# A change to a kernel

A Trainium2 kernel in raw Bass for eight cores. Each change is traced through the code before it is run; then its result is given, and at the end why.

## The inputs

From the reference program:

~~~python
kernel_name = 'mk_seq_preln_d1_jaxref_1024_be196f'
def setup_inputs(seed: int = 0):
    np.random.seed(seed)
    _w = jnp.asarray
    def _L0_attn_setup():
        import jax, jax.numpy as jnp
        import numpy as np
        B, T, E = (2, 2048, 1024)
        H, DH = (16, 64)
        DKV = 256
        DR = 32
        def _rope(x):
            d = x.shape[-1]
            t = x.shape[-2]
            half = d // 2
            inv = 1.0 / 10000.0 ** (jnp.arange(half, dtype=jnp.float32) / half)
            ang = jnp.arange(t, dtype=jnp.float32)[:, None] * inv[None, :]
            cos, sin = (jnp.cos(ang), jnp.sin(ang))
            x1, x2 = (x[..., :half], x[..., half:])
            return jnp.concatenate([x1 * cos - x2 * sin, x2 * cos + x1 * sin], axis=-1)
        key = jax.random.key(seed)
        ks = jax.random.split(key, 9)
        s = 0.02
        return {'x': jax.random.normal(ks[0], (B, T, E), dtype=jnp.float32), 'Wq': jax.random.normal(ks[1], (E, H * DH), dtype=jnp.float32) * s, 'Wqr': jax.random.normal(ks[2], (E, H * DR), dtype=jnp.float32) * s, 'Wkr': jax.random.normal(ks[3], (E, DR), dtype=jnp.float32) * s, 'Wkvd': jax.random.normal(ks[4], (E, DKV), dtype=jnp.float32) * s, 'Wku': jax.random.normal(ks[5], (DKV, H * DH), dtype=jnp.float32) * s, 'Wvu': jax.random.normal(ks[6], (DKV, H * DH), dtype=jnp.float32) * s, 'Wo': jax.random.normal(ks[7], (E, E), dtype=jnp.float32) * s, 'lobo_log': jnp.zeros((H,), dtype=jnp.float32)}
    _L0_attn_in = _L0_attn_setup()
    def _L0_ffn_setup():
        import jax, jax.numpy as jnp
        import numpy as np
        HIDDEN = 1024
        INNER = 4096
        def _weight_quant(w):
            scale = 1.0 / jnp.clip(jnp.mean(jnp.abs(w)), 1e-05)
            wq = jnp.clip(jnp.round(w * scale), -1.0, 1.0) / scale
            return w + jax.lax.stop_gradient(wq - w)
        def _act_quant(x):
            scale = 127.0 / jnp.clip(jnp.max(jnp.abs(x), axis=-1, keepdims=True), 1e-05)
            xq = jnp.clip(jnp.round(x * scale), -128.0, 127.0) / scale
            return x + jax.lax.stop_gradient(xq - x)
        def _bitlinear(x, w):
            return jnp.einsum('bsi,oi->bso', _act_quant(x), _weight_quant(w))
        key = jax.random.key(seed)
        k0, k1, k2, k3 = jax.random.split(key, 4)
        x = jax.random.normal(k0, (4, 2048, HIDDEN), dtype=jnp.float32)
        w_gate = jax.random.normal(k1, (INNER, HIDDEN), dtype=jnp.float32) / np.sqrt(HIDDEN)
        w_up = jax.random.normal(k2, (INNER, HIDDEN), dtype=jnp.float32) / np.sqrt(HIDDEN)
        w_down = jax.random.normal(k3, (HIDDEN, INNER), dtype=jnp.float32) / np.sqrt(INNER)
        return {'x': x, 'w_gate': w_gate, 'w_up': w_up, 'w_down': w_down}
    _L0_ffn_in = _L0_ffn_setup()
    _d = {
        "L0_attn_x": _L0_attn_in["x"],
        "L0_attn_Wq": _L0_attn_in["Wq"],
        "L0_attn_Wqr": _L0_attn_in["Wqr"],
        "L0_attn_Wkr": _L0_attn_in["Wkr"],
        "L0_attn_Wkvd": _L0_attn_in["Wkvd"],
        "L0_attn_Wku": _L0_attn_in["Wku"],
        "L0_attn_Wvu": _L0_attn_in["Wvu"],
        "L0_attn_Wo": _L0_attn_in["Wo"],
        "L0_attn_lobo_log": _L0_attn_in["lobo_log"],
        "L0_ffn_w_gate": _L0_ffn_in["w_gate"],
        "L0_ffn_w_up": _L0_ffn_in["w_up"],
        "L0_ffn_w_down": _L0_ffn_in["w_down"],
    }
    _x0 = _d["L0_attn_x"]
    _d["L0_attn_x"] = jax.random.normal(jax.random.fold_in(jax.random.key(seed), 1), (16, 2048, 1024), dtype=_x0.dtype)
    del _x0
    return _d
~~~

## The kernel

This version passes the check below. Parts that the changes do not touch are left out, as marked.

~~~python
import math
from contextlib import ExitStack
import numpy as np
import ml_dtypes
import concourse.bass as bass
import concourse.mybir as mybir
from concourse.bass_utils import run_bass_kernel_spmd
F32 = mybir.dt.float32
BF16 = mybir.dt.bfloat16
FP8 = mybir.dt.float8e4
U32 = mybir.dt.uint32
AF = mybir.ActivationFunctionType
ALU = mybir.AluOpType
AX = mybir.AxisListType
NCORE = 8
SEQ = 2
T = 2048
E = 1024
H, DH, DR, DKV = 16, 64, 32, 256
INNER = 4096
NST = 16
NTILE = SEQ * NST
NPAIR = H // 2
SCALE = 1.0 / math.sqrt(DH + DR)
EPS = 1e-5
NEG = -1.0e30
MAGIC = 1.5 * 2.0 ** 23
def host_constants():
# ... lines 29 to 42 left out
    c["c_tabk"] = np.concatenate(
        [np.tile(cos, (4, 1)), np.tile(sin, (4, 1))],
        axis=1).astype(np.float32)
    return c
def build_program():
# ... lines 48 to 51 left out
    def din(name, shape, dtype):
        d[name] = nc.dram_tensor(name, shape, dtype, kind="ExternalInput").ap()
    def dscr(name, shape, dtype):
        return nc.dram_tensor(name, shape, dtype, kind="Internal").ap()
# ... lines 56 to 71 left out
    out_d = nc.dram_tensor("out", [SEQ, T, E], F32, kind="ExternalOutput").ap()
# ... lines 73 to 75 left out
    def sb(name, shape, dtype, scope=ctx):
        return scope.enter_context(nc.sbuf_tensor(name, shape, dtype))
    def pst(name, shape, dtype, scope=ctx):
        return scope.enter_context(nc.psum_tensor(name, shape, dtype))
    def sem(name):
        return ctx.enter_context(nc.semaphore(name))
    def sems(name, n):
        return [sem("%s%d" % (name, b)) for b in range(n)]
    def need(eng, s, n):
        if n > 0:
            eng.wait_ge(s, n)
    class Own:
        def __init__(self, name):
            self.s = sem(name)
            self.n = 0
        def count(self, inst):
            self.n += 1
            return inst.then_inc(self.s, 1)
        def settle(self, eng):
            if self.n:
                eng.wait_ge(self.s, self.n)
# ... lines 97 to 111 left out
        def _(sync):
            for name, buf in (("c_ident", c_ident), ("c_mask", c_mask),
                              ("c_onesf", c_onesf), ("lobo4", lb4)):
                sync.dma_start(out=buf[:], in_=d[name]).then_inc(const_in, 16)
            sync.wait_ge(const_in, 16 * 4)
        @blk.scalar
        def _(scalar):
            scalar.wait_ge(const_in, 16 * 4)
            scalar.activation(out=c4[:], in_=lb4[:],
                              func=AF.Exp).then_inc(lobo_exp, 1)
        @blk.vector
        def _(vector):
            vown.count(vector.memset(epsc[:], EPS))
    att = ExitStack()
    hT = sb("hT", [128, 8 * T], BF16, att)
    V = sb("V", [128, NST * E], BF16, att)
# ... lines 128 to 134 left out
    QT = [[sb("QT%d%d" % (b, h), [128, T], BF16, att) for h in range(2)]
          for b in range(2)]
    KT = [[sb("KT%d%d" % (b, h), [128, T], BF16, att) for h in range(2)]
          for b in range(2)]
    tabq = sb("tabq", [128, T], F32, att)
    S = pst("S", [128, 4096], F32, att)
# ... lines 141 to 156 left out
    def q_matmuls(tensor, ps, P, hd, c):
        for k in range(8):
            a = 256 * k + 128 * hd
            mm = tensor.matmul(
                out=ps[:, 0:512], lhsT=wqb[P % 2][:, a:a + 128],
                rhs=hT[:, T * k + 512 * c:T * k + 512 * (c + 1)],
                start=(k == 0), stop=(k == 7))
        return mm
    def k_matmuls(tensor, ps, p, hd, c):
        for k in range(2):
            a = E * k + 64 * (2 * p + hd)
            mm = tensor.matmul(
                out=ps[0:64, 0:512], lhsT=wku[:, a:a + 64],
                rhs=latT[:, T * k + 512 * c:T * k + 512 * (c + 1)],
                start=(k == 0), stop=(k == 1))
        return mm
    def q_evict(vector, ps, P, hd, c):
        vector.tensor_tensor(QT[P % 2][hd][:, 512 * c:512 * (c + 1)],
                             ps[:, 0:512], tabq[:, 512 * c:512 * (c + 1)],
                             ALU.mult).then_inc(q_ev, 1)
    def k_evict(scalar, ps, P, hd, c):
        scalar.copy(out=KT[P % 2][hd][0:64, 512 * c:512 * (c + 1)],
                    in_=ps[0:64, 0:512]).then_inc(k_ev, 1)
    def load_wq(sync, P):
        p = P % NPAIR
        sync.dma_start(
            out=wq32[:].rearrange("p (k n) -> p k n", k=8),
            in_=d["wqp"].rearrange("(k p) n -> p k n", p=128)[
                :, :, 256 * p:256 * (p + 1)]).then_inc(wq_in, 16)
    def stage_prologue(s):
        sc = ExitStack()
        xb = [sb("xb%d_%d" % (s, b), [128, E], F32, sc) for b in range(3)]
        hb = [sb("hb%d_%d" % (s, b), [128, E], BF16, sc) for b in range(2)]
        tabk = sb("tabk%d" % s, [128, 2 * T], F32, sc)
        kra = sb("kra%d" % s, [128, 512], F32, sc)
# ... lines 192 to 202 left out
        with nc.Block() as blk:
            @blk.sync
            def _(sync):
                def load_x(i):
                    sync.dma_start(
                        out=xb[i % 3][:],
                        in_=d["x"][s, 128 * i:128 * i + 128, :]).then_inc(
                            a_x_in[i % 3], 16)
# ... lines 211 to 227 left out
                for i in range(NST):
                    I = NST * s + i
# ... lines 230 to 236 left out
                    if i == 4:
                        sync.wait_ge(wq_bf, P0 + 1)
                        load_wq(sync, P0 + 1)
                    if s == 0 and 6 <= i < 14:
                        k = i - 6
                        need(sync, a_wo, k - 1)
                        sync.dma_start(
                            out=wo32[k % 2][:],
                            in_=d["wo"][128 * k:128 * k + 128, :]).then_inc(
                                a_wo_in[k % 2], 16)
                    if s == 0 and 8 <= i:
                        k = i - 8
                        sync.wait_ge(a_wo, k + 1)
# ... lines 250 to 276 left out
            def _(vector):
                def stats(i):
                    I = NST * s + i
                    vector.wait_ge(a_x_in[i % 3],
                                   16 * ((6 if i % 3 == 0 else 5) * s
                                         + i // 3 + 1))
                    for f in range(2):
# ... lines 284 to 292 left out
                def hidden(i):
                    I = NST * s + i
                    vector.wait_ge(a_std, I + 1)
                    vown.count(vector.reciprocal(rs[:, i:i + 1],
                                                 sd[:, i:i + 1]))
                    vown.settle(vector)
                    need(vector, a_hT[i % 2], 16 * (I // 2))
                    vector.tensor_scalar(
                        out=hb[i % 2][:], in0=xb[i % 3][:],
                        scalar1=mv[:, 2 * i:2 * i + 1],
                        scalar2=rs[:, i:i + 1], op0=ALU.subtract,
                        op1=ALU.mult).then_inc(a_h, 1)
                def rope(c):
                    g = 4 * s + c
                    if c == 0:
                        vector.wait_ge(a_w_in[5], 16 * (s + 1))
                    vector.wait_ge(a_kr_ps, g + 1)
                    vown.count(vector.tensor_tensor(
                        kra[64:128, :], S[64:128, 1024:1536],
                        tabk[64:128, 512 * c:512 * (c + 1)], ALU.mult))
                    vector.tensor_tensor(
                        krb[64:128, :], S[64:128, 1536:2048],
                        tabk[64:128, T + 512 * c:T + 512 * (c + 1)],
                        ALU.mult).then_inc(a_kr, 1)
                    vown.settle(vector)
                    vector.wait_ge(a_kr, g + 1)
                    vector.tensor_tensor(
                        KT[0][0][64:128, 512 * c:512 * (c + 1)],
                        kra[64:128, :], krb[64:128, :],
                        ALU.add).then_inc(a_krd, 1)
                    vector.wait_ge(a_krd, g + 1)
                    for b, h in ((0, 1), (1, 0), (1, 1)):
                        vown.count(vector.tensor_copy(
                            out=KT[b][h][64:128, 512 * c:512 * (c + 1)],
                            in_=KT[0][0][64:128, 512 * c:512 * (c + 1)]))
                stats(0)
                for i in range(1, NST):
                    stats(i)
                    hidden(i - 1)
                    if i in (8, 12):
                        rope(i // 4 - 2)
                hidden(NST - 1)
                for c in (2, 3):
                    rope(c)
                if s == 0:
                    vector.wait_ge(a_tab, 16)
                for m in range(8):
                    c, hd = divmod(m, 2)
                    vector.wait_ge(q_ps, 8 * P0 + m + 1)
                    q_evict(vector, S[:, 3584:4096], P0, hd, c)
                if s == 1:
                    vector.wait_ge(w_sum, 1)
                    vown.count(vector.tensor_scalar(
                        out=mw[:, 0:3], in0=S[:, 0:3],
                        scalar1=1.0 / (INNER * E), scalar2=EPS, op0=ALU.mult,
                        op1=ALU.max))
                    vown.settle(vector)
                    vector.reciprocal(sw[:, 0:3], mw[:, 0:3]).then_inc(
                        w_mean, 1)
            @blk.scalar
            def _(scalar):
                def roots(c):
                    for i in range(4 * c, 4 * c + 4):
                        scalar.wait_ge(a_st, NST * s + i + 1)
                        scalar.activation(
                            out=sd[:, i:i + 1], in_=mv[:, 2 * i + 1:2 * i + 2],
                            func=AF.Sqrt, bias=epsc[:, 0:1]).then_inc(
                                a_std, 1)
                def evict(c):
                    g = 4 * s + c
                    scalar.wait_ge(a_lat_ps, g + 1)
                    scalar.copy(
                        out=latT3[:, :, 512 * c:512 * (c + 1)],
                        in_=S[:, 0:1024].rearrange("p (k t) -> p k t", k=2)
                    ).then_inc(a_lat, 1)
                    for i in range(4 * c, 4 * c + 4):
                        scalar.wait_ge(a_v_ps, NST * s + i + 1)
                        scalar.copy(out=V[:, E * i:E * (i + 1)],
                                    in_=S[:, 2048:3072]).then_inc(a_v, 1)
                if s == 0:
                    scalar.wait_ge(vown.s, 1)
                roots(0)
                roots(1)
                evict(0)
                roots(2)
                evict(1)
                roots(3)
                evict(2)
                evict(3)
                for m in range(8):
                    c, hd = divmod(m, 2)
                    scalar.wait_ge(k_ps, 8 * P0 + m + 1)
                    k_evict(scalar, S[:, 3072:3584], P0, hd, c)
            @blk.tensor
            def _(tensor):
                for c in range(4):
                    g = 4 * s + c
                    for b in range(2):
                        tensor.wait_ge(a_hT[b], 16 * (8 * s + 2 * c + 2))
                    if s == 0 and c == 0:
                        tensor.wait_ge(a_w, 4)
                    need(tensor, a_lat, g)
                    for m in range(2):
                        for k in range(8):
                            mm = tensor.matmul(
                                out=S[:, 512 * m:512 * (m + 1)],
                                lhsT=wkvd[:, DKV * k + 128 * m:
                                          DKV * k + 128 * (m + 1)],
                                rhs=hT[:, T * k + 512 * c:
                                       T * k + 512 * (c + 1)],
                                start=(k == 0), stop=(k == 7))
                    mm.then_inc(a_lat_ps, 1)
                    need(tensor, a_kr, g)
                    for m in range(2):
                        for k in range(8):
                            mm = tensor.matmul(
                                out=S[64:128, 1024 + 512 * m:
                                      1536 + 512 * m],
                                lhsT=wkr2[:, 128 * k + 64 * m:
                                          128 * k + 64 * (m + 1)],
                                rhs=hT[:, T * k + 512 * c:
                                       T * k + 512 * (c + 1)],
                                start=(k == 0), stop=(k == 7))
                    mm.then_inc(a_kr_ps, 1)
                    tensor.wait_ge(a_lat, g + 1)
                    for i in range(4 * c, 4 * c + 4):
                        need(tensor, a_v, NST * s + i)
                        for k in range(2):
                            for n in range(2):
                                mm = tensor.matmul(
                                    out=S[:, 2048 + 512 * n:
                                          2048 + 512 * (n + 1)],
                                    lhsT=latT[:, T * k + 128 * i:
                                              T * k + 128 * i + 128],
                                    rhs=wvu[:, E * k + 512 * n:
                                            E * k + 512 * (n + 1)],
                                    start=(k == 0), stop=(k == 1))
                        mm.then_inc(a_v_ps, 1)
                tensor.wait_ge(wq_bf, P0 + 1)
                for m in range(8):
                    c, hd = divmod(m, 2)
                    need(tensor, k_ev, 8 * P0 + m)
                    k_matmuls(tensor, S[:, 3072:3584], 0, hd,
                              c).then_inc(k_ps, 1)
                    need(tensor, q_ev, 8 * P0 + m)
                    q_matmuls(tensor, S[:, 3584:4096], P0, hd, c).then_inc(
                        q_ps, 1)
                if s == 1:
                    tensor.wait_ge(w_row, 3)
                    tensor.matmul(out=S[:, 0:3], lhsT=c_onesf[:],
                                  rhs=prow[:, 0:3], start=True,
                                  stop=True).then_inc(w_sum, 1)
        sc.close()
    NG = 64
    class Unit:
        pass
    units, kq_slot, pv_slot = [], {}, {}
    ring = 0
    npiece = 0
    for Gg in range(SEQ * (NG + 2)):
        sq, Gl = divmod(Gg, NG + 2)
        if Gl == 0:
            hold = [(), (), (), ()]
        for n4 in range(4):
            if Gl < NG:
                u = Unit()
                u.P = NPAIR * sq + Gl // 8
                u.n = 4 * (Gl % 8) + n4
                u.hd, u.r = n4 // 2, 1 - n4 % 2
                u.i = 15 - Gl % 8 if u.r else Gl % 8
                u.ki = 128 * (u.i + 1)
                u.pieces = []
                for col in range(0, u.ki, 1024):
                    npiece += 1
                    u.pieces.append((ring, col, min(1024, u.ki - col),
                                     hold[ring], npiece))
                    hold[ring] = (("exp", npiece),)
                    ring = (ring + 1) % 4
                u.last = npiece
                units.append(u)
            if n4 == 1 and Gl >= 2:
                g = NG * sq + Gl - 2
                pv_slot[g] = (ring, hold[ring])
                hold[ring] = (("at", g + 1),)
                ring = (ring + 1) % 4
            if n4 == 3 and Gl < NG - 8:
                m = 8 * (NPAIR * sq + Gl // 8 + 1) + Gl % 8
                kq_slot[m] = (ring, hold[ring])
                hold[ring] = (("q", m + 1), ("k", m + 1))
                ring = (ring + 1) % 4
    s_ps, s_nm, s_exp = sem("scores_ps"), sem("s_negmax"), sem("s_exp")
    p_T = sems("p_transposed", 4)
    pv_ps = sem("pv_ps")
    d_sum, d_rec, d_hl = sem("den_sum"), sem("den_rec"), sem("den_hilo")
    r_ps, r_sb = sem("r_ps"), sem("r_sb")
    at_sb, at_out = sem("at_sb"), sems("at_out", 2)
    w_in, w_pos, w_abs = sems("w_abs_in", 4), sem("w_pos"), sem("w_abs")
    t_in, t_c, t_q, t_out = (sems("t_in", 4), sem("t_c"), sem("t_q"),
                             sems("t_out", 3))
    released = {"exp": s_exp, "q": q_ev, "k": k_ev, "at": at_sb}
    def weight_piece(c):
        wi, a = divmod(c, 32)
        w = d[("wgT", "wuT", "wdT")[wi]]
        k, off = divmod(1024 * a, w.shape[1])
        return w.rearrange("(k p) n -> p k n", p=128)[:, k, off:off + 1024]
    def pieces_of(Gl):
        a = 3 * (Gl // 2) + Gl % 2
        return range(a, a + 1 + Gl % 2) if 0 <= Gl < NG else range(0)
    def stage_attention(s):
        sc = ExitStack()
        Pb = [sb("P%d_%d" % (s, b), [128, 1024 if b % 2 else T], BF16, sc)
              for b in range(4)]
        PT = [[sb("PT%d_%d%d" % (s, b, h), [128, 24 * 128], BF16, sc)
               for h in range(2)] for b in range(2)]
        nm = sb("nm%d" % s, [128, 8], F32, sc)
        nmt = sb("nmt%d" % s, [128, 4], F32, sc)
        den = [sb("den%d_%d" % (s, b), [128, 6], F32, sc) for b in range(2)]
        dsum = [sb("dsum%d_%d" % (s, b), [128, 4], F32, sc) for b in range(2)]
        rec = [sb("rec%d_%d" % (s, b), [128, 4], F32, sc) for b in range(2)]
        hi = [sb("hi%d_%d" % (s, b), [128, 256], BF16, sc) for b in range(2)]
        lo = [sb("lo%d_%d" % (s, b), [128, 256], BF16, sc) for b in range(2)]
        Rs = sb("Rs%d" % s, [128, 256], F32, sc)
        atb = [sb("atb%d_%d" % (s, b), [128, 256], BF16, sc) for b in range(2)]
        wr = [sb("wr%d_%d" % (s, b), [128, 1024], F32, sc) for b in range(4)]
        if s == 0:
            acc = sb("wacc", [128, 1024], F32, sc)
        else:
            w8 = [sb("w8o%d" % b, [128, 1024], FP8, sc) for b in range(3)]
        def unit(Gl, n4):
            return units[32 * NPAIR * s + 4 * Gl + n4]
        with nc.Block() as blk:
            @blk.sync
            def _(sync):
                def load_weights(Gl):
                    for c in pieces_of(Gl):
                        if s == 0:
                            need(sync, w_abs, c - 3)
                        else:
                            need(sync, t_q, c - 3)
                        sync.dma_start(
                            out=wr[c % 4][:], in_=weight_piece(c)).then_inc(
                                (w_in if s == 0 else t_in)[c % 4], 16)
                load_weights(0)
                for Gl in range(NG + 2):
                    Gg = NG * s + Gl
                    for n4 in range(4):
                        if Gl < NG:
                            u = unit(Gl, n4)
                            sync.wait_ge(s_exp, u.last)
                            if n4 == 0:
                                need(sync, pv_ps, Gg - 1)
                            o = 1024 * u.r
                            sync.dma_start_transpose(
                                out=PT[Gl % 2][u.hd][:, o:o + u.ki].rearrange(
                                    "p (j q) -> p j q", q=128),
                                in_=Pb[n4][:, 0:u.ki]).then_inc(p_T[n4], 16)
                        if n4 == 0 and Gl % 8 == 1 and Gl < NG - 16:
                            P = NPAIR * s + Gl // 8 + 2
                            sync.wait_ge(wq_bf, P)
                            load_wq(sync, P)
                        if n4 == 2 and Gl >= 2:
                            p, g = divmod(Gl - 2, 8)
                            sync.wait_ge(at_sb, Gg - 1)
                            sync.dma_start(
                                out=attnT_scr[s, p].rearrange(
                                    "p (i q) -> p i q", q=128)[
                                        :, g:16 - g:15 - 2 * g, :],
                                in_=atb[Gl % 2][:].rearrange(
                                    "p (r q) -> p r q", r=2)).then_inc(
                                        at_out[Gl % 2], 16)
                        if n4 == 2:
                            load_weights(Gl + 1)
                        if s == 1 and n4 == 3:
                            for c in pieces_of(Gl - 1):
                                wi, a = divmod(c, 32)
                                sync.wait_ge(t_q, c + 1)
                                sync.dma_start(
                                    out=w8_scr[wi, :, 1024 * a:
                                               1024 * (a + 1)],
                                    in_=w8[c % 3][:]).then_inc(
                                        t_out[c % 3], 16)
                for b in range(2):
                    sync.wait_ge(at_out[b], 16 * (NG // 2) * (s + 1))
                if s == 1:
                    for b in range(3):
                        sync.wait_ge(t_out[b], 16 * 32)
            @blk.tensor
            def _(tensor):
                def hold_for(waits):
                    for name, n in waits:
                        tensor.wait_ge(released[name], n)
                def scores(u):
                    q = QT[u.P % 2][u.hd]
                    kt = KT[u.P % 2][u.hd]
                    for slot, col, w, waits, k in u.pieces:
                        hold_for(waits)
                        o = 1024 * slot
                        for b in range(0, w, 512):
                            ww = min(512, w - b)
                            end = col + b + ww == u.ki
                            mm = tensor.matmul(
                                out=S[:, o + b:o + b + ww],
                                lhsT=q[:, 128 * u.i:128 * u.i + 128],
                                rhs=kt[:, col + b:col + b + ww],
                                start=True, stop=not end)
                        if end:
                            mm = tensor.matmul(
                                out=S[:, o + w - 128:o + w], lhsT=c_ident[:],
                                rhs=c_mask[:], start=False, stop=True)
                        mm.then_inc(s_ps, 1)
                def pv(Gl, o):
                    p, g = divmod(Gl, 8)
                    for j in range(16 - g):
                        for hd in range(2):
                            a = E * j + 64 * (2 * p + hd)
                            pt = PT[Gl % 2][hd]
                            if j <= g:
                                mm = tensor.matmul(
                                    out=S[64 * hd:64 * hd + 64,
                                          o:o + 256].rearrange(
                                              "p (r q) -> p r q", q=128),
                                    lhsT=V[:, a:a + 64],
                                    rhs=pt[:, 0:2048].rearrange(
                                        "p (r j q) -> p r j q", r=2,
                                        q=128)[:, :, j, :],
                                    start=(j == 0), stop=False)
                            else:
                                mm = tensor.matmul(
                                    out=S[64 * hd:64 * hd + 64,
                                          o + 128:o + 256],
                                    lhsT=V[:, a:a + 64],
                                    rhs=pt[:, 1024 + 128 * j:
                                           1152 + 128 * j],
                                    start=False, stop=(j == 15 - g))
                    mm.then_inc(pv_ps, 1)
                def reciprocals(Gl, o):
                    for r in range(2):
                        for part, src in enumerate((hi, lo)):
                            mm = tensor.matmul(
                                out=S[:, o + 128 * r:o + 128 * r + 128],
                                lhsT=src[Gl % 2][:, 128 * r:128 * r + 128],
                                rhs=c_ident[:], start=(part == 0),
                                stop=(part == 1))
                    mm.then_inc(r_ps, 1)
                for Gl in range(NG + 2):
                    Gg = NG * s + Gl
                    for n4 in range(4):
                        if Gl < NG:
                            u = unit(Gl, n4)
                            if u.n == 0:
                                tensor.wait_ge(q_ev, 8 * (u.P + 1))
                                tensor.wait_ge(k_ev, 8 * (u.P + 1))
                            scores(u)
                        if n4 == 1 and Gl >= 2:
                            slot, waits = pv_slot[Gg - 2]
                            hold_for(waits)
                            tensor.wait_ge(d_hl, Gg - 1)
                            reciprocals(Gl - 2, 1024 * slot + 512)
                            for b in range(4):
                                tensor.wait_ge(p_T[b], 16 * (Gg - 1))
                            pv(Gl - 2, 1024 * slot)
                        if n4 == 3 and Gl < NG - 8:
                            P = NPAIR * s + Gl // 8 + 1
                            m = 8 * P + Gl % 8
                            c, hd = divmod(Gl % 8, 2)
                            slot, waits = kq_slot[m]
                            tensor.wait_ge(wq_bf, P + 1)
                            hold_for(waits)
                            o = 1024 * slot
                            k_matmuls(tensor, S[:, o:o + 512], P % NPAIR, hd,
                                      c).then_inc(k_ps, 1)
                            q_matmuls(tensor, S[:, o + 512:o + 1024], P, hd,
                                      c).then_inc(q_ps, 1)
            @blk.vector
            def _(vector):
                def maximum(u):
                    U = 32 * u.P + u.n
                    col = nm[:, U % 8:U % 8 + 1]
                    if len(u.pieces) == 1:
                        o = 1024 * u.pieces[0][0]
                        vector.wait_ge(s_ps, u.last)
                        vector.tensor_reduce(
                            out=col, in_=S[:, o:o + u.ki], axis=AX.X,
                            op=ALU.max, negate=True).then_inc(s_nm, 1)
                        return
                    h = 2 * u.hd
                    need(vector, s_nm, U - 1)
                    for x, (slot, c0, w, waits, k) in enumerate(u.pieces):
                        o = 1024 * slot
                        vector.wait_ge(s_ps, k)
                        vown.count(vector.tensor_reduce(
                            out=nmt[:, h + x:h + x + 1], in_=S[:, o:o + w],
                            axis=AX.X, op=ALU.max, negate=True))
                    vown.settle(vector)
                    vector.tensor_tensor(col, nmt[:, h:h + 1],
                                         nmt[:, h + 1:h + 2],
                                         ALU.min).then_inc(s_nm, 1)
                def magnitude(c):
                    w = wr[c % 4][:].bitcast(U32)
                    vector.wait_ge(w_in[c % 4], 16 * (c // 4 + 1))
                    vector.tensor_scalar(
                        out=w, in0=w, scalar1=0x7fffffff, scalar2=None,
                        op0=ALU.bitwise_and).then_inc(w_pos, 1)
                def ternary(c):
                    vector.wait_ge(t_c, c + 1)
                    need(vector, t_out[c % 3], 16 * (c // 3))
                    vector.tensor_scalar(
                        out=w8[c % 3][:], in0=wr[c % 4][:], scalar1=-1.0,
                        scalar2=None, op0=ALU.max,
                        saturate=False).then_inc(t_q, 1)
                for Gl in range(NG + 2):
                    Gg = NG * s + Gl
                    for n4 in range(4):
                        if Gl < NG:
                            maximum(unit(Gl, n4))
                        if n4 == 1 and Gl >= 2:
                            b = Gl % 2
                            o = 1024 * pv_slot[Gg - 2][0]
                            vector.wait_ge(r_sb, Gg - 1)
                            vector.wait_ge(pv_ps, Gg - 1)
                            need(vector, at_out[b], 16 * ((Gg - 2) // 2))
                            vector.tensor_tensor(
                                atb[b][:], S[:, o:o + 256], Rs[:],
                                ALU.mult).then_inc(at_sb, 1)
                        if n4 == 1 and 1 <= Gl <= NG:
                            b = (Gl - 1) % 2
                            vector.wait_ge(d_sum, Gg)
                            vector.reciprocal(rec[b][:],
                                              dsum[b][:]).then_inc(d_rec, 1)
                        if n4 % 2 == 1:
                            x = n4 // 2
                            if s == 0:
                                for c in pieces_of(Gl)[x:x + 1]:
                                    magnitude(c)
                            else:
                                for c in pieces_of(Gl - 1)[x:x + 1]:
                                    ternary(c)
                        if s == 0 and n4 == 3 and Gl in (22, 43, 64):
                            wi = Gl // 21 - 1
                            vector.wait_ge(w_abs, 32 * (wi + 1))
                            vector.tensor_reduce(
                                out=prow[:, wi:wi + 1], in_=acc[:], axis=AX.X,
                                op=ALU.add).then_inc(w_row, 1)
                        if n4 == 3 and Gl < NG - 8:
                            P = NPAIR * s + Gl // 8 + 1
                            m = 8 * P + Gl % 8
                            c, hd = divmod(Gl % 8, 2)
                            o = 1024 * kq_slot[m][0] + 512
                            vector.wait_ge(q_ps, m + 1)
                            q_evict(vector, S[:, o:o + 512], P, hd, c)
            @blk.scalar
            def _(scalar):
                if s == 0:
                    scalar.wait_ge(lobo_exp, 1)
                for Gl in range(NG + 2):
                    Gg = NG * s + Gl
                    for n4 in range(4):
                        if n4 == 0 and Gl >= 2:
                            o = 1024 * pv_slot[Gg - 2][0] + 512
                            scalar.wait_ge(r_ps, Gg - 1)
                            need(scalar, at_sb, Gg - 2)
                            scalar.copy(out=Rs[:],
                                        in_=S[:, o:o + 256]).then_inc(r_sb, 1)
                        if Gl < NG:
                            u = unit(Gl, n4)
                            U = 32 * u.P + u.n
                            scalar.wait_ge(s_nm, U + 1)
                            need(scalar, p_T[n4], 16 * (U // 4))
                            for x, (slot, c0, w, waits, k) in enumerate(
                                    u.pieces):
                                a = 4 + u.hd if x else 2 * u.r + u.hd
                                scalar.activation(
                                    out=Pb[n4][:, c0:c0 + w],
                                    in_=S[:, 1024 * slot:1024 * slot + w],
                                    func=AF.Exp,
                                    bias=nm[:, U % 8:U % 8 + 1],
                                    accum_out=den[Gl % 2][:, a:a + 1]
                                ).then_inc(s_exp, 1)
                        if n4 == 3 and Gl < NG - 8:
                            P = NPAIR * s + Gl // 8 + 1
                            m = 8 * P + Gl % 8
                            c, hd = divmod(Gl % 8, 2)
                            o = 1024 * kq_slot[m][0]
                            scalar.wait_ge(k_ps, m + 1)
                            k_evict(scalar, S[:, o:o + 512], P, hd, c)
            @blk.gpsimd
            def _(gpsimd):
                if s == 1:
                    gpsimd.wait_ge(w_mean, 1)
                def sum_of_magnitudes(c):
                    wi, a = divmod(c, 32)
                    w = wr[c % 4]
                    gpsimd.wait_ge(w_pos, c + 1)
                    if a == 0:
                        need(gpsimd, w_row, wi)
                        gpsimd.tensor_copy(out=acc[:],
                                           in_=w[:]).then_inc(w_abs, 1)
                        return
                    gpsimd.wait_ge(w_abs, c)
                    gpsimd.tensor_tensor(acc[:], acc[:], w[:],
                                         ALU.add).then_inc(w_abs, 1)
                def rounded(c):
                    wi = c // 32
                    w = wr[c % 4]
                    gpsimd.wait_ge(t_in[c % 4], 16 * (c // 4 + 1))
                    gown.count(gpsimd.tensor_scalar(
                        out=w[:], in0=w[:], scalar1=sw[:, wi:wi + 1],
                        scalar2=MAGIC, op0=ALU.mult, op1=ALU.add))
                    gown.settle(gpsimd)
                    gpsimd.tensor_scalar(
                        out=w[:], in0=w[:], scalar1=MAGIC, scalar2=1.0,
                        op0=ALU.subtract, op1=ALU.min).then_inc(t_c, 1)
                for Gl in range(NG + 1):
                    Gg = NG * s + Gl
                    b = (Gl - 1) % 2
                    if Gl >= 1:
                        p = (Gl - 1) // 8
                        gpsimd.wait_ge(s_exp, unit(Gl - 1, 3).last)
                        need(gpsimd, d_rec, Gg - 2)
                        gown.count(gpsimd.tensor_tensor(
                            dsum[b][:], den[b][:, 0:4],
                            c4[:, 4 * p:4 * p + 4], ALU.add))
                        gown.settle(gpsimd)
                        gpsimd.tensor_tensor(
                            dsum[b][:, 2:4], dsum[b][:, 2:4], den[b][:, 4:6],
                            ALU.add).then_inc(d_sum, 1)
                    if Gl % 8 == 2 and Gl < NG - 16:
                        P = NPAIR * s + Gl // 8 + 2
                        gpsimd.wait_ge(wq_in, 16 * (P + 1))
                        need(gpsimd, q_ps, 8 * (P - 1))
                        gpsimd.tensor_copy(out=wqb[P % 2][:],
                                           in_=wq32[:]).then_inc(wq_bf, 1)
                    if s == 0:
                        for c in pieces_of(Gl - 1):
                            sum_of_magnitudes(c)
                    else:
                        for c in pieces_of(Gl):
                            rounded(c)
                    if Gl >= 1:
                        gpsimd.wait_ge(d_rec, Gg)
                        need(gpsimd, r_ps, Gg - 2)
                        rb = rec[b][:].unsqueeze(2).to_broadcast([128, 4, 64])
                        h3 = hi[b][:].rearrange("p (u c) -> p u c", u=4)
                        l3 = lo[b][:].rearrange("p (u c) -> p u c", u=4)
                        gown.count(gpsimd.tensor_copy(out=h3, in_=rb))
                        gown.settle(gpsimd)
                        gpsimd.tensor_tensor(l3, rb, h3,
                                             ALU.subtract).then_inc(d_hl, 1)
        sc.close()
    for s in range(SEQ):
        stage_prologue(s)
        stage_attention(s)
    att.close()
    ffn = ExitStack()
    f_w_in, f_wo_in = sems("f_w_in", 12), sem("f_wo_in")
    f_at_in, f_x_in = sems("f_at_in", 2), sems("f_x_in", 2)
    f_o_ps, f_x2, f_h2 = sem("f_o_ps"), sem("f_x2"), sem("f_h2")
    f_xq, f_xqT = sem("f_xq"), sems("f_xqT", 2)
    f_g_ps, f_u_ps, f_d_ps = sem("f_g_ps"), sem("f_u_ps"), sem("f_d_ps")
    f_gate, f_gup, f_q, f_gT = (sem("f_gate"), sem("f_gup"), sem("f_gupq"),
                                sem("f_gT"))
    f_o, f_out = sem("f_o"), sems("f_out", 2)
    f_var, f_std = sem("f_var"), sem("f_std")
    w8g = sb("w8g", [128, 8 * INNER], FP8, ffn)
    w8u = sb("w8u", [128, 8 * INNER], FP8, ffn)
    w8d = sb("w8d", [128, 32 * E], FP8, ffn)
    wosb = sb("wosb", [128, 8 * E], BF16, ffn)
    aT = [sb("aT%d" % b, [128, E], BF16, ffn) for b in range(2)]
    xb = [sb("fx%d" % b, [128, E], F32, ffn) for b in range(2)]
    x2 = [sb("x2_%d" % b, [128, E], F32, ffn) for b in range(3)]
    h2 = sb("h2", [128, E], F32, ffn)
    xq = sb("xq", [128, E], BF16, ffn)
    xqT = [sb("xqT%d" % b, [128, E], BF16, ffn) for b in range(2)]
    gates = [sb("gates%d" % b, [128, 1024], F32, ffn) for b in range(2)]
    gup = sb("gup", [128, INNER], F32, ffn)
    gupq = sb("gupq", [128, INNER], BF16, ffn)
    gqT = sb("gqT", [128, INNER], BF16, ffn)
    osb = [sb("osb%d" % b, [128, E], F32, ffn) for b in range(2)]
    fst = sb("fst", [128, 16], F32, ffn)
    fmv = sb("fmv", [128, 16], F32, ffn)
    mx = sb("mx", [128, 16], F32, ffn)
    fg = sb("fg", [128, NTILE], F32, ffn)
    fu = sb("fu", [128, NTILE], F32, ffn)
    fd = sb("fd", [128, NTILE], F32, ffn)
    psG = pst("psG", [128, 1024], F32, ffn)
    psU = pst("psU", [128, 1024], F32, ffn)
    psD = pst("psD", [128, 1024], F32, ffn)
    psO = pst("psO", [128, 1024], F32, ffn)
    with nc.Block() as blk:
        @blk.sync
        def _(sync):
            def load_tile(t):
                s, i = divmod(t, NST)
                need(sync, f_o_ps, t - 1)
                sync.dma_start(
                    out=aT[t % 2][:].rearrange("p (k t) -> p k t", k=8),
                    in_=attnT_scr[s, :, :, 128 * i:128 * i + 128].rearrange(
                        "k p t -> p k t")).then_inc(f_at_in[t % 2], 16)
                need(sync, f_x2, t - 1)
                sync.dma_start(out=xb[t % 2][:],
                               in_=d["x"][s, 128 * i:128 * i + 128, :]
                               ).then_inc(f_x_in[t % 2], 16)
            def transpose_xq(t):
                sync.wait_ge(f_xq, t + 1)
                need(sync, f_u_ps, 4 * (t - 1))
                sync.dma_start_transpose(
                    out=xqT[t % 2][:].rearrange("p (k t) -> p k t", k=8),
                    in_=xq[:]).then_inc(f_xqT[t % 2], 16)
            def store(t):
                s, i = divmod(t, NST)
                sync.wait_ge(f_o, t + 1)
                sync.dma_start(out=out_d[s, 128 * i:128 * i + 128, :],
                               in_=osb[t % 2][:]).then_inc(f_out[t % 2], 16)
# ... lines 906 to 943 left out
        def _(tensor):
            def project(t):
                tensor.wait_ge(f_at_in[t % 2], 16 * (t // 2 + 1))
                need(tensor, f_x2, t)
                for k in range(8):
                    for n in range(2):
                        mm = tensor.matmul(
                            out=psO[:, 512 * n:512 * (n + 1)],
                            lhsT=aT[t % 2][:, 128 * k:128 * k + 128],
                            rhs=wosb[:, E * k + 512 * n:E * k + 512 * (n + 1)],
                            start=(k == 0), stop=(k == 7))
                mm.then_inc(f_o_ps, 1)
            tensor.wait_ge(f_wo_in, 16)
            project(0)
            for t in range(NTILE + 1):
                if t < NTILE:
                    tensor.wait_ge(f_xqT[t % 2], 16 * (t // 2 + 1))
                    for Q in range(4):
                        u = 4 * t + Q
                        for x, ps, wsb, free, done in (
# ... lines 964 to 977 left out
                            mm.then_inc(done, 1)
                        if Q == 1 and t + 1 < NTILE:
                            project(t + 1)
                if t > 0:
# ... lines 982 to 996 left out
        def _(scalar):
            def root(t):
                scalar.wait_ge(f_var, t + 1)
                scalar.activation(out=fmv[:, 3:4], in_=fmv[:, 1:2],
                                  func=AF.Sqrt, bias=epsc[:, 0:1]).then_inc(
                                      f_std, 1)
            root(0)
            for t in range(NTILE):
                for Q in range(4):
                    if Q == 2 and t + 1 < NTILE:
                        root(t + 1)
                    u = 4 * t + Q
# ... lines 1009 to 1062 left out
            def product(t, Q):
                u = 4 * t + Q
                q4 = slice(1024 * Q, 1024 * (Q + 1))
                vector.wait_ge(f_gate, u + 1)
                vector.wait_ge(f_u_ps, u + 1)
                vown.settle(vector)
                vector.tensor_tensor(gup[:, q4], psU[:], gates[u % 2][:],
                                     ALU.mult).then_inc(f_gup, 1)
                vector.wait_ge(f_gup, u + 1)
                vown.count(vector.tensor_reduce(
                    out=mx[:, Q:Q + 1], in_=gup[:, q4], axis=AX.X,
                    op=ALU.max, apply_absolute_value=True))
# ... lines 1075 to 1102 left out
            def output(t):
                vector.wait_ge(f_d_ps, t + 1)
                need(vector, f_out[t % 2], 16 * (t // 2))
                vown.settle(vector)
                vector.scalar_tensor_tensor(
                    out=osb[t % 2][:], in0=psD[:], scalar=fd[:, t:t + 1],
                    in1=x2[t % 3][:], op0=ALU.mult, op1=ALU.add).then_inc(
                        f_o, 1)
# ... lines 1111 to 1125 left out
def make_inputs(full_inputs, core):
# ... lines 1127 to 1138 left out
    m = {
# ... lines 1140 to 1147 left out
        "lobo4": np.ascontiguousarray(np.broadcast_to(
            np.tile(lobo, (1, 2, 1)).reshape(1, 32), (128, 32))),
# ... lines 1150 to 1155 left out
def kernel(**inputs):
    nc, _ = build_program()
    in_maps = [make_inputs(inputs, c) for c in range(NCORE)]
    res = run_bass_kernel_spmd(nc, in_maps, core_ids=list(range(NCORE)))
    out = np.concatenate([np.asarray(r["out"]) for r in res.results], axis=0)
    return out.astype(np.float32)
~~~

## The check

Each version is built for the chip and then run in the instruction-level simulator with its race detector on. The run must end, and the outputs must be finite and agree with the reference within bounds. A version can fail by a data race, a semaphore race, a deadlock, NaN or inf, wrong values, a read of memory that it has not written, or a refusal by the build. The simulator fills memory that was never written with NaN and refuses most reads of bytes that still belong to an earlier tile.

## Change 1, to the kernel above

~~~diff
--- before.py
+++ after.py
@@ -458,7 +458,7 @@
                 u = Unit()
                 u.P = NPAIR * sq + Gl // 8
                 u.n = 4 * (Gl % 8) + n4
-                u.hd, u.r = n4 // 2, 1 - n4 % 2
+                u.hd, u.r = n4 % 2, 1 - n4 // 2
                 u.i = 15 - Gl % 8 if u.r else Gl % 8
                 u.ki = 128 * (u.i + 1)
                 u.pieces = []
@@ -500,7 +500,7 @@
         return range(a, a + 1 + Gl % 2) if 0 <= Gl < NG else range(0)
     def stage_attention(s):
         sc = ExitStack()
-        Pb = [sb("P%d_%d" % (s, b), [128, 1024 if b % 2 else T], BF16, sc)
+        Pb = [sb("P%d_%d" % (s, b), [128, T if b < 2 else 1024], BF16, sc)
               for b in range(4)]
         PT = [[sb("PT%d_%d%d" % (s, b, h), [128, 24 * 128], BF16, sc)
                for h in range(2)] for b in range(2)]
@@ -539,7 +539,7 @@
                         if Gl < NG:
                             u = unit(Gl, n4)
                             sync.wait_ge(s_exp, u.last)
-                            if n4 == 0:
+                            if n4 < 2:
                                 need(sync, pv_ps, Gg - 1)
                             o = 1024 * u.r
                             sync.dma_start_transpose(
@@ -705,7 +705,7 @@
                     for n4 in range(4):
                         if Gl < NG:
                             maximum(unit(Gl, n4))
-                        if n4 == 1 and Gl >= 2:
+                        if n4 == 2 and Gl >= 2:
                             b = Gl % 2
                             o = 1024 * pv_slot[Gg - 2][0]
                             vector.wait_ge(r_sb, Gg - 1)
@@ -747,7 +747,7 @@
                 for Gl in range(NG + 2):
                     Gg = NG * s + Gl
                     for n4 in range(4):
-                        if n4 == 0 and Gl >= 2:
+                        if n4 == 2 and Gl >= 2:
                             o = 1024 * pv_slot[Gg - 2][0] + 512
                             scalar.wait_ge(r_ps, Gg - 1)
                             need(scalar, at_sb, Gg - 2)
~~~

### Trace

1. The hunks, in order.
 - `u.hd, u.r`: unit order in a group becomes (hd0,r1), (hd1,r1), (hd0,r0), (hd1,r0). It touches `pieces`, the ring of four PSUM slots and `hold`.
 - `Pb`: buffers 0 and 1 become 2048 wide, 2 and 3 become 1024.
 - sync: the `pv_ps` wait stands before the transposes of n4 0 and 1.
 - vector: the `atb` product moves from n4 1 to n4 2.
 - scalar: the `Rs` copy, with its `r_ps` and `at_sb` waits, moves from n4 0 to n4 2.

2. Widths. r=1 has ki = 128*(16-g), 2048 down to 1152, so two pieces. r=0 has ki = 128..1024, so one. `Pb[0]` and `Pb[1]` receive r=1, and `Pb[2]`, `Pb[3]` at most 1024 columns. PT offset `1024 * u.r` plus ki ends at 3072 = 24*128. The space total does not change.

3. Ring by hand. Gl=0: n0 in 0,1; n1 in 2,3; n2 in 0; n3 in 1; kq in 2. Gl=1: n0 3,0; n1 1,2; n2 3; n3 0; kq 1. Gl=2: n0 2,3; n1 0,1; pv 2; n2 3; n3 0; kq 1; the next group starts at 2 again. From Gl=56 there is no kq: n0 2,3; n1 0,1; pv 2; n2 3; n3 0; then n0 1,2. The tail pv of Gl=65 holds on the `at` of Gl=63's pv. Piece numbers follow the order in which tensor and scalar run.

4. Does pv deadlock, now that it takes n0's first slot? It waits for that piece's exp. Had the `Rs` copy stayed at n4 0, scalar would wait on `r_ps` before that exp. The copy now follows exps 0 and 1, so the reciprocals and then pv can issue; the reciprocals give `r_ps`, then come `r_sb`, exp 2. At Gl+1, slot 2 waits `at` from vector's n4 2 of Gl, which needs max(2), `r_sb` and `pv_ps`, all issued earlier by tensor. No cycle.

5. Sync at Gl, n4 0 waits `pv_ps >= Gg - 1`, which pv(Gl-2) gives after scores 1. Pv needs `p_T` of Gl-2 and `d_hl` Gg-1, neither from sync's group Gl. At n4 2 `at_sb >= Gg - 1` needs vector's n4 2, whose `at_out` comes from Gl-2. The s=1 loads wait `t_q`, given by vector up to n4 3 of Gl; that needs exp 1, `t_c` and stores issued earlier. These waits can all be met.

6. What did the moved `r_ps` wait order? At Gl it implied `d_hl` Gg-1, hence gpsimd's read of `den[Gl%2]` in iteration Gl-1, before exps 0 and 1 of Gl rewrite that buffer through `accum_out`. Is that a race now? Vector at Gl-1, n4 1 runs `vector.wait_ge(d_sum, Gg)` with that group's Gg, before its maximum of (Gl,0). Scalar waits `s_nm, U + 1` from that maximum. gpsimd settles its first read and counts `d_sum` on the second. So the reads are over; `s_nm` closes it.

7. What did the moved product order on vector? It preceded the reciprocal, and its `r_sb` covered gpsimd's reads of `rec`. Now reciprocal at Gl writes `rec[(Gl-1)%2]`, last read in gpsimd iteration Gl-2, which ends at `d_hl` Gg-2. The product at Gl-1, n4 2 waited `r_sb` Gg-2, behind `r_ps` Gg-2, behind tensor's `d_hl` Gg-2. Example Gl=3: reader is iteration 1, `d_hl` 1, covered by the product at Gl=2. For Gl 1 and 2 there is no earlier reader in the stage.

8. `nmt` now serves units 0 and 1 back to back. They use columns 0,1 and 2,3 through `h = 2 * u.hd`; the former reader is U-4, and `need(vector, s_nm, U - 1)` covers it. `nm[U%8]` is reused eight units later; the new pieces hold on exps far past U, as n0's slot 3 on exp 2 of the previous group. Covered.

9. Transposes: each `p_T[n4]` still gets one per group, and scalar waits `16 * (U // 4)` before refilling `Pb[n4]`, so no two DMAs share an unmet count. PT for n4 2 and 3 is guarded by the earlier `pv_ps` waits on the same queue.

10. PSUM banks: pv uses `o:o+256` and r uses `o+512:o+768`, two banks. `Rs` reads after `r_ps`; the product reads after `r_sb` and `pv_ps`; the slot is released by `at`. The Trainium skill asks for guarding by bank, and these waits do so. `Rs` reuse is held by `at_sb` Gg-2.

11. Numbers: `a = 4 + u.hd if x else 2 * u.r + u.hd` still places sums by hd and r, so `dsum`, `c4`, `hi` and `lo` keep their meaning. Operand kinds and engines are unchanged.

12. Weighing: no fault was found. The riskiest new access is the exp's `accum_out` into `den` ahead of the `r_ps` wait, closed by the `d_sum` wait before the maximum that gives `s_nm`. The forecast is that the check passes.

Verdict before the run: it passes the check (chance of passing: 92 in 100).

### Result

The version passed the check. It also gave the right result on a Trainium2 chip.

## Why change 1 passed

A near version deadlocked:

~~~text
DeadlockException: Deadlock detected!
simulate(): machine quiescent with 5 timeline(s) still parked — deadlock:
  Core 0: ACT waits for PE, PE waits for ACT.
  Core 0: ACT is stuck at I-7968 (EventSemaphore, just before kernel.py:754): r_ps (Sem153) is 0 and must be >= 1. PE I-1916 (Matmult, kernel.py:631) would add 1, but comes 5 instructions after I-1911, where PE is stuck; 127 more instructions would add to it.
  Core 0: PE is stuck at I-1911 (EventSemaphore, just before kernel.py:631): s_exp (Sem144) is 12 and must be >= 13. ACT I-7972 (Activation, kernel.py:764) would add 1, but comes 4 instructions after I-7968, where ACT is stuck; 755 more instructions would add to it.
[cut]
~~~

From that version to this one:

~~~diff
--- before.py
+++ after.py
@@ -706,5 +706,5 @@
                         if Gl < NG:
                             maximum(unit(Gl, n4))
-                        if n4 == 1 and Gl >= 2:
+                        if n4 == 2 and Gl >= 2:
                             b = Gl % 2
                             o = 1024 * pv_slot[Gg - 2][0]
@@ -748,5 +748,5 @@
                     Gg = NG * s + Gl
                     for n4 in range(4):
-                        if n4 == 0 and Gl >= 2:
+                        if n4 == 2 and Gl >= 2:
                             o = 1024 * pv_slot[Gg - 2][0] + 512
                             scalar.wait_ge(r_ps, Gg - 1)
~~~

The easiest place to break is the PSUM ring. With the new unit order, both two-piece units run before the PV product. In group Gl=2 unit 0 takes slots 2 and 3, unit 1 takes 0 and 1, and pv gets slot 2 again, held by unit 0's first piece.

Groups 0 and 1 hold six pieces each, so that piece is number 13. Tensor's `hold_for(waits)` therefore asks for `s_exp` 13 ahead of `reciprocals`.

In the near version scalar still ran `scalar.wait_ge(r_ps, Gg - 1)` at `n4 == 0`, ahead of unit 0's exps. The message shows that cycle: ACT waits for `r_ps` 1, PE waits for `s_exp` 13 while it is 12, and I-7972 would add it four instructions after the stuck ACT wait.

`if n4 == 2 and Gl >= 2:` on scalar puts exps 13 to 16 first, so pv can issue. The rule comes from the code and the message: no in-order engine may wait for a result whose producer waits for that engine's later work.

The kernel before the change was safe with the copy at n4 0. In groups 2 to 63 only three pieces preceded pv, so its slot was held by the previous group's K and Q evictions or, in groups 57 to 63, where the previous group has none, by its last exp. All of these come before the `r_ps` wait.

The vector hunk is not in the printed cycle. Whether the scalar hunk alone would pass is not run.

The trace in hindsight. Step 4 decided it: it names the cycle that the near version's message reports, and the moved copy that breaks it. Its phrase "all issued earlier by tensor" is wrong for `r_sb`, which scalar's copy gives, and for max(2), which runs on vector. The tensor work behind them is issued earlier, so "No cycle" stands. Step 3's ring recounts correctly, including slot 2 for pv at Gl=2.

Step 5 is false in one place: `t_q` "given by vector up to n4 3 of Gl". For Gl=2, `pieces_of(3)` is 4 and 5, needing `t_q` 1 and 2. The second comes from `ternary(1)`, at n4 1 of Gl=2. For Gl=3, piece 6 needs 3, given at Gl=2. The latest is n4 1, so the conclusion stands.

The waits in steps 6 and 7 recount correctly. The passing run settles the doubts over `den` and `rec` for the detector, and the chip run gave the right result. No step rested on left-out lines.

To carry over. When reordering work changes which ring slot a later product gets, recompute what holds that slot. Then check that no in-order engine waits for the product before issuing the work that frees the slot.
